# A change to a kernel

A Trainium2 kernel in Tile. Each change is traced through the code before it is run; then its result is given, and at the end why.

## The inputs

From the reference program:

~~~python
kernel_name = 'mk_macaron_d1_jaxref_r4_e3b5d6'
~~~

The reference program's inputs, by name, type and shape:

~~~text
L0_attn_x: float32 [2, 1024, 512]
L0_attn_Wq: float32 [512, 512]
L0_attn_Wk: float32 [512, 512]
L0_attn_Wv: float32 [512, 256]
L0_attn_Wgk1: float32 [512, 16]
L0_attn_Wgk2: float32 [16, 512]
L0_attn_bgk2: float32 [512]
L0_attn_Wg: float32 [512, 256]
L0_attn_Wnorm: float32 [64]
L0_attn_Wo: float32 [256, 512]
L0_ffn_gate_w: float32 [64, 512]
L0_ffn_mask_up_w: float32 [8, 512, 8]
L0_ffn_gate_proj_w: float32 [8, 352, 512]
L0_ffn_up_proj_w: float32 [8, 352, 512]
L0_ffn_down_proj_w: float32 [8, 512, 352]
L0_ffn_inv_map: int32 [8, 8]
~~~

## The kernel

This version passes the check below. Parts that the changes do not touch are left out, as marked.

~~~python
from contextlib import ExitStack, nullcontext
from itertools import chain, islice, repeat
import concourse.bass as bass
import concourse.tile as tile
from concourse import mybir
from concourse._compat import with_exitstack
from concourse.masks import make_identity
F32 = mybir.dt.float32
F32R = mybir.dt.float32r
I32 = mybir.dt.int32
U32 = mybir.dt.uint32
AF = mybir.ActivationFunctionType
ALU = mybir.AluOpType
AX = mybir.AxisListType
PSUM = bass.MemoryType.PSUM
DRAM = bass.MemoryType.DRAM
P = 128
B, L, D = 2, 1024, 512
NT = B * L
NJ = NT // P
KD = D // P
EPS = 1e-5
H, DK, DV, LOW = 4, 128, 64, 16
CH = 64
TA = 256
NBLK = TA // P
NTA = L // TA
GATE_NORM = 16.0
NE, NG, GS, DI = 64, 8, 8, 352
GC = (DI + P - 1) // P
NC = NG * GC
TF = 512
NTT = TF // P
ENDS = (0, NG - 1)
CAP = 1472
TILES = [min(TF, CAP - i) for i in range(0, CAP, TF)]
NYD = len(TILES) * TF
LROW = 32
RING = 5
UNITS = 3
ITEM = UNITS * D
NSTG = 3
NAT = 14
NEG = -3.0e38
TINY = 2.0 ** -126
ORDER = [0, 2, 1, 3]
# ... lines 47 to 62 left out
):
    nc = tc.nc
    glob = ctx.enter_context(tc.tile_pool(name="glob", bufs=1))
    ring = ctx.enter_context(tc.tile_pool(name="ring", bufs=RING))
    stgp = ctx.enter_context(tc.tile_pool(name="stg", bufs=NSTG))
    xnp = ctx.enter_context(tc.tile_pool(name="xnp", bufs=4))
    sml = ctx.enter_context(tc.tile_pool(name="sml", bufs=2))
    dram = ctx.enter_context(tc.tile_pool(name="dram", bufs=1, space=DRAM))
    psm = ctx.enter_context(tc.tile_pool(name="psm", bufs=3, space=PSUM))
    psp = ctx.enter_context(tc.tile_pool(name="psp", bufs=1, space=PSUM))
    def ctile(shape, name, dtype=F32):
        return glob.tile(shape, dtype, tag=name, name=name)
    def dtile(shape, name):
        return dram.tile(shape, F32, tag=name, name=name)
    def pm():
        return psm.tile([P, D], F32, tag="m", name="pm")
    def pp():
        return psp.tile([P, D], F32, tag="p", name="pp")
    def py(i, shape, name):
        return psp.tile(shape, F32, tag=f"y{i}", name=name)
    xr = x.rearrange("b (n p) d -> (b n) p d", p=P)
    outr = out.rearrange("b (n p) d -> (b n) p d", p=P)
    X = [ctile([P, D], f"X{j}") for j in range(NJ)]
    for j in range(NTT):
        (nc.scalar if j % 2 else nc.sync).dma_start(X[j], xr[j])
    nc.scalar.preload_act_table_set("exp_and_others")
    xn_d = [dtile([P, 2, KD, TF], f"xn_d{t}") for t in range(NT // TF)]
    sm_d = [[dtile([P, TF], f"sm_d{h}_{t}") for t in range(NT // TF)] for h in range(2)]
    lrow_d = [dtile([TF, NG, LROW], f"lrow_d{t}") for t in range(NT // TF)]
    xnr_d = dtile([NT, D], "xnr_d")
    list_d = {g: dtile([NT, LROW], f"list_d{g}") for g in range(NG) if g not in ENDS}
    y_d = [dtile([NYD, D], f"y_d{i}") for i in range(2)]
    mt_d = {c: dtile([P, 2 * P], f"mt_d{c}") for c in range(NC) if c // GC in ENDS}
    ident = ctile([P, P], "ident")
    make_identity(nc, ident)
    identr = ctile([P, P], "identr", F32R)
    nc.gpsimd.tensor_copy(identr, ident)
    fold = ctile([P, NE], "fold")
    rmask = ctile([P, 10], "rmask")
    rgroup = ctile([P, 1], "rgroup")
    before = ctile([P, P], "before")
    allones = ctile([P, P], "allones")
    from_end = ctile([P, NJ], "from_end")
    token = ctile([P, NJ], "token")
    sh = ctile([P, NJ, NG], "sh")
    place_f = ctile([P, NJ, NG], "place_f")
    place_i = ctile([P, NJ, NG], "place_i", I32)
    yrow_i = ctile([P, NJ, NG], "yrow_i", I32)
    count = ctile([P, NJ + 1, NG], "count")
    most = ctile([1, 1], "most", I32)
    lrow = ctile([P, NTT, NG, LROW], "lrow", F32R)
    mgw = [ctile([P, D], f"mgw{h}", F32R) for h in range(2)]
    mhalf = ctile([P, NBLK * H], "mhalf")
    nc.gpsimd.memset(mhalf, -0.5)
    class Feeder:
        def __init__(self):
# ... lines 119 to 124 left out
            self.first = {}
            self.last = {}
            self.order = []
            for u, (kind, n, c, _) in enumerate(self.units):
                key = (kind, n, c)
                if key not in self.first:
                    self.first[key] = u
                    self.order.append(key)
                self.last[key] = u
            self.slots = {}
            self.stg = {}
# ... lines 136 to 138 left out
        def load(self):
            u = self.loaded
            if u >= len(self.units) or u - self.split >= NSTG:
                return
            kind, n, c, i = self.units[u]
            src = w_ffn if kind == "f" else w_att
            t = stgp.tile([P, D], F32, tag="stg", name="stg")
            nc.sync.dma_start(t, src[c][:, i * D : (i + 1) * D])
            self.stg[u] = t
            self.loaded += 1
        def step(self):
# ... lines 150 to 158 left out
            if u == self.first[key]:
                self.slots[key] = ring.tile([P, 2 * ITEM], F32R, tag="w", name="w")
# ... lines 161 to 164 left out
            hi = t[:, i * D : (i + 1) * D]
            nc.scalar.copy(hi, s)
            sub = nc.gpsimd if u < UNITS or (u < 15 and i == 2) else nc.vector
            queue = pow_first if sub is nc.gpsimd else norm_first
            with tc.issue_after(queue[0].ins) if u < 15 else nullcontext():
                sub.tensor_tensor(t[:, ITEM + i * D : ITEM + (i + 1) * D], s, hi, ALU.subtract)
            self.split += 1
            return True
        def tick(self, n):
            for _ in range(n):
                if not self.step():
                    break
            for _ in range(NSTG):
                self.load()
        def get(self, kind, n, c):
            key = (kind, n, c)
            while self.split <= self.last[key]:
                assert self.step(), key
            return self.slots[key]
        def retire(self):
            self.retired += 1
# ... lines 186 to 194 left out
    perm = ctile([NE, NE], "perm")
    tables = {"on": False, "set": None, "last": None}
    ORDER_ONLY = mybir.DependencyInfo(mybir.DependencyClass.NoSync, mybir.DependencyReason.DATA)
    def in_order(i):
        if tables["last"] is not None:
            tc.add_manual_dep(i.ins, tables["last"].ins.name, ORDER_ONLY, reason="table order")
        tables["last"] = i
    def act(out, in_, func, **kw):
        if tables["on"]:
            need = "sigmoid_and_others" if func == AF.Sigmoid else "natural_log_exp_and_others"
            if tables["set"] != need:
                in_order(nc.scalar.preload_act_table_set(need))
                tables["set"] = need
        i = nc.scalar.activation(out, in_, func, **kw)
        if tables["on"]:
            in_order(i)
        else:
            tables["last"] = i
    def attention_setup():
        for half in range(2):
            nc.gpsimd.dma_start(wn[half * 64 : half * 64 + 64], wnorm.unsqueeze(1))
        gk1 = stgp.tile([P, D], F32, tag="stg", name="gk1")[:, 0 : KD * LOW]
        gk1 = gk1.rearrange("p (k n) -> p k n", n=LOW)
        nc.gpsimd.dma_start(gk1, wgk1.rearrange("(k p) n -> p k n", p=P))
        nc.gpsimd.memset(gk1s.bitcast(F32), 0.0)
        for q in range(3):
            nc.gpsimd.tensor_copy(gk1s[:, :, q * 32 : q * 32 + LOW], gk1)
        nc.gpsimd.tensor_tensor(gk1s[:, :, 96 : 96 + LOW], gk1, gk1s[:, :, 0:LOW], ALU.subtract)
        gk2 = stgp.tile([P, D], F32, tag="stg", name="gk2")
        nc.gpsimd.memset(gk2, 0.0)
        for q in range(4):
            nc.gpsimd.dma_start(gk2[q * 32 : q * 32 + LOW], wgk2)
        for q in (0, 2):
            nc.gpsimd.dma_start(gk2[q * 32 + LOW : q * 32 + LOW + 1], bgk2.unsqueeze(0))
        nc.gpsimd.tensor_copy(gk2s, gk2)
        nc.gpsimd.tensor_tensor(gk2s[64:96], gk2[64:96], gk2s[64:96], ALU.subtract)
    def mm3(dst, lh, ll, rh, rl, start, stop):
        nc.tensor.matmul(dst, lh, rh, start=start, stop=False)
        nc.tensor.matmul(dst, lh, rl, start=False, stop=False)
        nc.tensor.matmul(dst, ll, rh, start=False, stop=stop)
    def layernorm_stats(js, after=None):
        n = len(js)
        st = sml.tile([P, n, 6], F32, tag="ln_st", name="ln_st")
        mv = sml.tile([P, n, 2], F32, tag="ln_mv", name="ln_mv")
        for i, j in enumerate(js):
            st_i = nc.vector.bn_stats(st[:, i], X[j])
            if after is not None:
                tc.add_manual_dep(st_i.ins, after.ins.name, ORDER_ONLY, reason="norm order")
            nc.vector.bn_aggr(mv[:, i], st[:, i])
        ve = sml.tile([P, n], F32, tag="ln_ve", name="ln_ve")
        nc.vector.tensor_scalar(ve, mv[:, :, 1], EPS, None, ALU.add)
        rstd = sml.tile([P, n], F32, tag="ln_rstd", name="ln_rstd")
        pow_end[0] = nc.gpsimd.tensor_tensor(rstd, ve, mhalf[:, :n], ALU.pow)
        return mv, rstd
    def normed_T(j, i, mv, rstd, xh, xl, ps, r, keep=False):
        xn = rt.tile([P, D], F32, tag="b2", name="xn", bufs=2)
# ... lines 251 to 261 left out
    rt = ctx.enter_context(tc.tile_pool(name="rt", bufs=1))
    def router_setup(setup, gw, idx_i):
        def stile(shape, name, dtype=F32):
            return setup.tile(shape, dtype, tag=name, name=name)
# ... lines 266 to 299 left out
    def list_setup():
# ... lines 301 to 308 left out
        ti = rt.tile([P, 2, NJ], I32, tag="ti", name="ti")
# ... lines 310 to 313 left out
    def rows_setup():
        for h in range(2):
            raw = stgp.tile([P, D], F32, tag="stg", name="raw")
            nc.gpsimd.dma_start(raw, mask_up4[h])
            nc.gpsimd.tensor_copy(mgw[h], raw)
            nc.gpsimd.tensor_tensor(raw, raw, mgw[h], ALU.subtract)
            nc.gpsimd.tensor_scalar(raw, raw, rmask[:, 9:10], None, ALU.mult)
            nc.gpsimd.tensor_scalar(mgw[h], mgw[h], rmask[:, 8:9], None, ALU.mult)
            nc.gpsimd.tensor_tensor(mgw[h], mgw[h], raw, ALU.add)
        zero = stgp.tile([P, D], F32, tag="stg", name="zero")
        nc.gpsimd.memset(zero, 0.0)
# ... lines 325 to 327 left out
    def prep(t, res, alloc, each=False):
        js = range(t * NTT, (t + 1) * NTT)
        xh = xnp.tile([P, KD, TF], F32R, tag="xn", name="xh")
        xl = xnp.tile([P, KD, TF], F32R, tag="xn", name="xl")
        res["xn"] = (xh, xl)
        stats = None if each else layernorm_stats(js, prep_end[0])
        yield
        for i, j in enumerate(js):
            mv, rstd = layernorm_stats([j]) if each else stats
            normed_T(j, i, mv, rstd, xh, xl, pm() if each else alloc(), 0 if each else i, True)
            yield
        nc.sync.dma_start(xn_d[t][:, 0], xh.bitcast(F32))
        nc.sync.dma_start(xn_d[t][:, 1], xl.bitcast(F32))
        pl = alloc()
        for n, xx in enumerate((xh, xl)):
            for k in range(KD):
                nc.tensor.matmul(
                    pl, gws[:, k].rearrange("p a e -> p (a e)"), xx[:, k],
                    start=(n == 0 and k == 0), stop=(n == 1 and k == KD - 1),
                )
        lgT = rt.tile([P, TF], F32, tag="b2", name="lgT", bufs=2)
        nc.scalar.copy(lgT, pl)
        yield
        pl = alloc()[:, 0 : NTT * NE].rearrange("p (i e) -> p i e", e=NE)
        for i in range(NTT):
            nc.tensor.matmul(pl[:, i], lgT[:, i * P : (i + 1) * P], fold, start=True, stop=True)
        lg = rt.tile([P, NTT, NE], F32, tag="lg", name="lg")
        nc.vector.tensor_copy(lg, pl)
        yield
        mx = sml.tile([P, NTT, 8], F32, tag="mx", name="mx")
        rest = rt.tile([P, NTT, NE], F32, tag="rest", name="rest")
# ... lines 359 to 361 left out
        ex = rt.tile([P, NTT, NE], F32, tag="ex", name="ex")
        nc.vector.tensor_tensor(ex, lg, mx[:, :, 0:1].to_broadcast([P, NTT, NE]), ALU.subtract)
        act(ex, ex, AF.Exp)
        yield
        ssum = sml.tile([P, NTT], F32, tag="ssum", name="ssum")
        nc.vector.tensor_reduce(ssum, ex, AX.X, ALU.add)
        rsum = sml.tile([P, NTT], F32, tag="rsum", name="rsum")
# ... lines 369 to 372 left out
        nc.vector.scalar_tensor_tensor(ex, ex, TINY, ex, ALU.is_ge, ALU.mult)
        yield
        pw = alloc()[0:NE]
        for i in range(NTT):
            nc.tensor.transpose(pw[:, i * P : (i + 1) * P], ex[:, i], ident)
        wT = rt.tile([NE, TF], F32, tag="b2", name="wT", bufs=2)
        nc.scalar.copy(wT, pw)
        yield
        pf = alloc()[:, 0 : NTT * NE].rearrange("p (i e) -> p i e", e=NE)
        for i in range(NTT):
            nc.tensor.matmul(pf[:, i], wT[:, i * P : (i + 1) * P], perm, start=True, stop=True)
        fl = rt.tile([P, NTT * NG, GS], F32, tag="lg", name="fl")
        nc.vector.tensor_copy(fl, pf.rearrange("p i (g s) -> p (i g) s", s=GS))
        es = rt.tile([P, NTT * NG, GS], F32, tag="rest", name="es")
        act(es, fl, AF.Exp)
        sc = sml.tile([P, NTT * NG], F32, tag="sc", name="sc")
# ... lines 389 to 391 left out
        )
        shp = [P, NTT * NG, GS]
        nc.vector.scalar_tensor_tensor(es, fl, 0.0, es, ALU.not_equal, ALU.mult)
        gs = sml.tile([P, NTT * NG], F32, tag="gs", name="gs")
        nc.vector.tensor_reduce(gs, es, AX.X, ALU.add)
        em = sml.tile([P, NTT * NG], F32, tag="em", name="em")
        nc.vector.tensor_scalar(em, gs, 0.0, None, ALU.is_equal)
        nc.vector.tensor_tensor(es, es, em.unsqueeze(2).to_broadcast(shp), ALU.add)
        nc.vector.scalar_tensor_tensor(gs, em, float(GS), gs, ALU.mult, ALU.add)
        nc.vector.reciprocal(gs, gs)
        nc.vector.tensor_tensor(es, es, gs.unsqueeze(2).to_broadcast(shp), ALU.mult)
        lr3 = lrow.rearrange("p i g c -> p (i g) c")
        nc.vector.tensor_copy(lr3[:, :, 0:GS], es)
        prep_end[0] = nc.vector.tensor_tensor(
            lr3[:, :, GS : 2 * GS], es, lr3[:, :, 0:GS], ALU.subtract
        )
        nc.gpsimd.tensor_copy(lr3[:, :, 2 * GS : 3 * GS], lr3[:, :, 0:GS])
        yield
        for h in range(2):
            ph = alloc()
            for i in range(NTT):
                nc.tensor.matmul(
                    ph[:, i * P : (i + 1) * P],
                    lrow[:, i, 4 * h : 4 * h + 4].rearrange("p g c -> p (g c)"), identr,
                    start=True, stop=True,
                )
            if h == 0:
                sm = res["sm"] = rt.tile([P, TF], F32R, tag="sm", name="sm", bufs=2)
            else:
                sm = rt.tile([P, TF], F32, tag="b2", name="sm", bufs=2)
            nc.scalar.copy(sm, ph)
            nc.sync.dma_start(sm_d[h][t], sm.bitcast(F32))
            yield
    def place(t, alloc):
        o = ORDER.index(t) * NTT
        blk = slice(t * NTT, (t + 1) * NTT)
        sel = sml.tile([P, NTT, NG], F32, tag="sel", name="sel")
        nc.vector.tensor_scalar(sel, sh[:, blk], 0.0, None, ALU.is_gt)
        nc.gpsimd.tensor_copy(
            lrow[:, :, :, 3 * GS], token[:, blk].unsqueeze(2).to_broadcast([P, NTT, NG])
        )
        nc.sync.dma_start(
            lrow_d[t].rearrange("(i p) g c -> p i (g c)", p=P),
            lrow.bitcast(F32).rearrange("p i g c -> p i (g c)"),
        )
        pc = alloc()[:, 0 : 2 * NTT * NG].rearrange("p (a i g) -> p a i g", a=2, g=NG)
        for a, m in enumerate((before, allones)):
            nc.tensor.matmul(pc[:, a], m, sel, start=True, stop=True)
        yield
        for i in range(NTT):
            nc.vector.tensor_tensor(count[:, o + i + 1], count[:, o + i], pc[:, 1, i], ALU.add)
        un = sml.tile([P, NTT, NG], F32, tag="un", name="un")
        nc.vector.scalar_tensor_tensor(
            un, sel, 0.0, from_end[:, o : o + NTT].unsqueeze(2).to_broadcast([P, NTT, NG]),
            ALU.is_equal, ALU.mult,
        )
        nc.vector.tensor_tensor(un, un, count[:, o : o + NTT], ALU.add)
        nc.vector.tensor_tensor(place_f[:, blk], un, pc[:, 0], ALU.add)
        nc.vector.tensor_copy(place_i[:, blk], place_f[:, blk])
        nc.vector.tensor_scalar(un, place_f[:, blk], float(CAP), None, ALU.min)
        nc.vector.tensor_copy(yrow_i[:, blk], un)
        if t == ORDER[-1]:
            mf = sml.tile([1, 1], F32, tag="mf", name="mf")
            nc.vector.tensor_reduce(mf, count[0:1, NJ, 1 : NG - 1], AX.X, ALU.max)
            nc.vector.tensor_copy(most, mf)
        yield
        for i in range(NTT):
            to_list(1, t * NTT + i, lrow.bitcast(F32)[:, i, 1])
            yield
    def to_list(g, j, rows):
        nc.gpsimd.indirect_dma_start(
            out=list_d[g][:, :],
            out_offset=bass.IndirectOffsetOnAxis(ap=place_i[:, j, g : g + 1], axis=0),
            in_=rows, in_offset=None,
        )
    def ffn(n, res0, filler, last):
        first = n == 0
        with ExitStack() as es:
            kr = es.enter_context(tc.tile_pool(name=f"kr{n}", bufs=2, reuse_waits="tile"))
            kf = es.enter_context(tc.tile_pool(name=f"kf{n}", bufs=2, reuse_waits="tile"))
            fill = []
            def slot():
                for it, k in fill:
                    for _ in range(k):
                        next(it, None)
            def drain():
                for it, _ in fill:
                    for _ in it:
                        pass
            pend = []
            steps = [0]
            def chunk(w, nt, xh, xl, mt=None, sm=None):
                wk = w.rearrange("p (h u) -> p h u", h=2)
                si = steps[0]
                steps[0] += 1
                s = slice(0, nt)
                for half in range(2):
                    ps = py(2 * si + half, [P, D], "pgu") if first and si < 2 else pm()
                    ps = ps[:, s]
                    for k in range(KD):
                        o = k * 256 + half * P
                        mm3(
                            ps, wk[:, 0, o : o + P], wk[:, 1, o : o + P], xh[:, k, s], xl[:, k, s],
                            k == 0, mt is None and k == KD - 1,
                        )
                    if mt is not None:
                        nc.tensor.matmul(
                            ps, mt[:, half * P : half * P + P], sm, start=False, stop=True
                        )
                    if half == 0:
                        a = kf.tile([P, TF], F32, tag="a", name="a")
                        act(a[:, s], ps, AF.Sigmoid)
                        nc.vector.tensor_tensor(a[:, s], a[:, s], ps, ALU.mult)
                    else:
                        nc.vector.tensor_tensor(a[:, s], a[:, s], ps, ALU.mult)
                        ah = kr.tile([P, TF], F32R, tag="ah", name="ah")
                        nc.scalar.copy(ah[:, s], a[:, s])
                        al = kr.tile([P, TF], F32R, tag="al", name="al")
                        nc.vector.tensor_tensor(al[:, s], a[:, s], ah[:, s], ALU.subtract)
                    slot()
                return ah, al
            def down():
                if not pend:
                    return
                c, w, nt, ah, al, d, retire, end = pend.pop()
# ... lines 517 to 519 left out
                for b in range(NTT):
                    s = slice(b * P, min(nt, (b + 1) * P))
                    mm3(
                        d["y"][b][0 : s.stop - s.start], ah[:, s], al[:, s], w[:, 2 * D : 3 * D],
# ... lines 524 to 529 left out
            def run(c, nt, d, mt, retire, end):
                w = feeder.get("f", n, c)
                ah, al = chunk(w, nt, d["xn"][0], d["xn"][1], mt, d.get("sm"))
                down()
                pend.append((c, w, nt, ah, al, d, retire, end))
                slot()
                if c % GC == GC - 1:
                    drain()
                feeder.tick(UNITS)
            def load_mu(kd, h):
                t = [kd.tile([P, D], F32R, tag=f"mu_{a}", name=f"mu_{a}", bufs=1) for a in "hl"]
                src = mu[:, :, h * 32 : h * 32 + 32].rearrange("p k (g s) -> p k g s", s=GS)
                hi, lo = (v.rearrange("p (k g q s) -> p k g q s", g=4, q=4, s=GS) for v in t)
                for q in range(4):
                    nc.vector.tensor_copy(hi[:, :, :, q], src)
                    nc.vector.tensor_tensor(lo[:, :, :, q], src, hi[:, :, :, q], ALU.subtract)
                return t
            def make_mt(kd, c, mus, w):
                g = (c // GC) % 4
                pt = (pm() if c < GC else pp())[:, 0 : 2 * P]
                for i, (a, half) in enumerate(((0, 0), (0, 1), (1, 0))):
                    for k in range(KD):
                        nc.tensor.matmul(
                            pt, mus[a][:, k * P : (k + 1) * P],
                            w[:, half * ITEM + k * 256 : half * ITEM + k * 256 + 256],
                            start=(i == 0 and k == 0), stop=(i == 2 and k == KD - 1),
                        )
                hi = kd.tile([P, TF], F32R, tag="lm", name="mth")[:, 0 : 2 * P]
                nc.scalar.copy(hi, pt)
                lo = kf.tile([P, D], F32, tag="row", name="mtl", bufs=4)[:, 0 : 2 * P]
                nc.vector.tensor_tensor(lo, pt, hi, ALU.subtract)
                nc.vector.tensor_scalar(lo, lo, rmask[:, 4 + g : 5 + g], None, ALU.mult)
                mt = kr.tile([P, 2 * P], F32R, tag="mt", name="mt", bufs=GC)
                nc.vector.scalar_tensor_tensor(mt, hi, rmask[:, g : g + 1], lo, ALU.mult, ALU.add)
                nc.sync.dma_start(mt_d[c], mt.bitcast(F32))
                return mt
            def load_mt(c):
                mt = kr.tile([P, 2 * P], F32R, tag="mt", name="mt", bufs=GC)
                nc.sync.dma_start(mt.bitcast(F32), mt_d[c])
                return mt
            def load_tile(t, h):
                xh = xnp.tile([P, KD, TF], F32R, tag="xn", name="xh")
                xl = xnp.tile([P, KD, TF], F32R, tag="xn", name="xl")
                nc.sync.dma_start(xh.bitcast(F32), xn_d[t][:, 0])
                nc.sync.dma_start(xl.bitcast(F32), xn_d[t][:, 1])
                sm = rt.tile([P, TF], F32R, tag="sm", name="sm", bufs=2)
                nc.sync.dma_start(sm.bitcast(F32), sm_d[h][t])
                return {"xn": (xh, xl), "sm": sm}
            def add_dense(g, t):
                def end(y):
                    for b in range(NTT):
                        j = t * NTT + b
                        nc.vector.scalar_tensor_tensor(
                            X[j], y[b], sh[:, j, g : g + 1], X[j], ALU.mult, ALU.add
                        )
                        if g == ENDS[-1]:
                            last(j)
                return end
            def load_list(g, t):
                d = {}
                for i in range(NTT):
                    j = t * NTT + i
                    if i == 0:
                        lr = kr.tile([P, NTT, LROW], F32, tag="lr", name="lr")
                        nc.sync.dma_start(
                            lr, lrow_d[t].rearrange("(i p) g c -> g p i c", p=P)[g]
                        )
                    to_list(g, j, lr[:, i])
                    yield
            def lists(g):
                for t in ORDER:
                    yield from load_list(g, t)
            def bring(g, j, d, ks):
                h, q = divmod(g, 4)
                nt = TILES[j]
                lt = rt.tile([P, TF], F32R, tag="sm", name="lt", bufs=2)
                l4 = lt.bitcast(F32).rearrange("p (b c) -> p b c", c=P)
                nc.gpsimd.memset(lt.bitcast(F32), 0.0)
                nc.sync.dma_start(
                    l4[:, :, q * LROW : q * LROW + LROW],
                    list_d[g][j * TF : (j + 1) * TF].rearrange("(b p) c -> p b c", p=P),
                )
                ids = sml.tile([P, NTT], I32, tag="ids", name="ids")
                nc.vector.tensor_copy(ids, l4[:, :, q * LROW + 3 * GS])
                xr = {}
                def gather(b):
                    xr[b] = kf.tile([P, D], F32, tag="row", name="xr", bufs=4)
                    nc.gpsimd.indirect_dma_start(
                        out=xr[b][:, :], out_offset=None, in_=xnr_d[:, :],
                        in_offset=bass.IndirectOffsetOnAxis(ap=ids[:, b : b + 1], axis=0),
                    )
                def masked(b):
                    ps = pp()
                    nc.tensor.matmul(ps, lm[:, b * P : (b + 1) * P], mgw[h], start=True, stop=True)
                    nc.vector.tensor_tensor(xr[b], xr[b], ps, ALU.add)
                def turn(b):
                    s = slice(b * P, min(nt, (b + 1) * P))
                    m = s.stop - s.start
                    pt = pp().rearrange("p (k s) -> p k s", k=KD)
                    for k in range(KD):
                        nc.tensor.transpose(
                            pt[:, k, 0:m], xr[b][0:m, k * P : (k + 1) * P], ident[0:m, 0:m]
                        )
                    nc.scalar.copy(xh[:, :, s], pt[:, :, 0:m])
                    nc.vector.tensor_tensor(xl[:, :, s], pt[:, :, 0:m], xh[:, :, s], ALU.subtract)
                yield
                gather(0)
                gather(1)
                pl = pp()
                for b in range(NTT):
                    nc.tensor.matmul(
                        pl[:, b * P : (b + 1) * P], lt[:, b * P : (b + 1) * P], identr,
                        start=True, stop=True,
                    )
                lm = ks.tile([P, TF], F32R, tag="lm", name="lm")
                nc.scalar.copy(lm, pl)
                xh = xnp.tile([P, KD, TF], F32R, tag="xn", name="xh")
                xl = xnp.tile([P, KD, TF], F32R, tag="xn", name="xl")
                d["xn"] = (xh, xl)
                yield
                yield
                masked(0)
                gather(2)
                yield
                for b in range(NTT):
                    turn(b)
                    if b + 1 < NTT:
                        masked(b + 1)
                    if b + 3 < NTT:
                        gather(b + 3)
                    yield
            def store_y(g, j):
                def end(y):
                    for b in range(NTT):
                        r = j * TF + b * P
                        m = min(P, TILES[j] - b * P)
                        yb = kf.tile([P, D], F32, tag="yb", name="yb", bufs=NTT)
                        nc.scalar.copy(yb[0:m], y[b][0:m])
                        nc.sync.dma_start(y_d[g % 2][r : r + m], yb[0:m])
                return end
            def add_list(g):
                todo = []
                for t in ORDER:
                    for i in range(NTT):
                        j = t * NTT + i
                        yg = kf.tile([P, D], F32, tag="row", name="yg", bufs=4)
                        nc.gpsimd.indirect_dma_start(
                            out=yg[:, :], out_offset=None, in_=y_d[g % 2][:, :],
                            in_offset=bass.IndirectOffsetOnAxis(ap=yrow_i[:, j, g : g + 1], axis=0),
                        )
                        todo.append((j, yg))
                        if len(todo) > 2:
                            add(g, *todo.pop(0))
                        yield
                while todo:
                    add(g, *todo.pop(0))
                    yield
            def add(g, j, yg):
                nc.vector.scalar_tensor_tensor(
                    X[j], yg, sh[:, j, g : g + 1], X[j], ALU.mult, ALU.add
                )
            def overflow():
                TO = 2 * P
                with tc.If(nc.values_load(most[0:1, 0:1], min_val=0, max_val=NT) > CAP), \
                        tc.tile_pool(name=f"ov{n}", bufs=1) as ov:
                    so = ov.tile([P, NJ, NG], F32, name="so")
                    nc.vector.scalar_tensor_tensor(so, place_f, float(CAP), sh, ALU.is_ge, ALU.mult)
                    w = ov.tile([P, ITEM], F32, name="w")
                    mc = ov.tile([P, KD, P], F32, name="mc")
                    mt = ov.tile([P, 2 * P], F32, name="mt")
                    rows = ov.tile([P, 1], F32, name="rows")
                    xs, xl = (
                        [
                            kf.tile([P, D], F32, tag=tag, name="xo", bufs=4)
# ... lines 704 to 708 left out
                    sm = rt.tile([P, TF], F32, tag="b2", name="sm", bufs=2)[:, 0:TO]
                    a = kf.tile([P, TF], F32, tag="a", name="a")[:, 0:TO]
                    for c in range(GC, NC - GC):
                        g = c // GC
                        h, q = divmod(g, 4)
                        if c % GC == 0:
                            nc.vector.tensor_scalar(
                                rows, rgroup, float(q), rmask[:, 8:9], ALU.is_equal, ALU.mult
                            )
                            v = mc.rearrange("p k (g q s) -> p k g q s", q=4, s=GS)
                            for q in range(4):
                                nc.vector.tensor_copy(
                                    v[:, :, :, q],
                                    mu[:, :, h * 32 : h * 32 + 32].rearrange("p k (g s) -> p k g s", s=GS),
                                )
                        nc.sync.dma_start(w, w_ffn[c])
                        pt = pm()[:, 0 : 2 * P]
                        for k in range(KD):
                            nc.tensor.matmul(
                                pt, mc[:, k], w[:, k * 256 : k * 256 + 256],
                                start=k == 0, stop=k == KD - 1,
                            )
                        nc.vector.tensor_scalar(mt, pt, rows, None, ALU.mult)
                        for i in range(NT // TO):
                            t, o = divmod(i * TO, TF)
                            nc.sync.dma_start(sm, sm_d[h][t][:, o : o + TO])
                            for k in range(2):
                                xk = slice(2 * k, 2 * k + 2)
                                nc.sync.dma_start(xs[k], xn_d[t][:, 0, xk, o : o + TO])
                                nc.sync.dma_start(xl[k], xn_d[t][:, 1, xk, o : o + TO])
                                nc.vector.tensor_tensor(xs[k], xs[k], xl[k], ALU.add)
                            for half in range(2):
                                ps = pm()[:, 0:TO]
                                for k in range(KD):
                                    nc.tensor.matmul(
                                        ps, w[:, k * 256 + half * P : k * 256 + half * P + P],
                                        xs[k // 2][:, k % 2], start=k == 0, stop=False,
                                    )
                                nc.tensor.matmul(
                                    ps, mt[:, half * P : half * P + P], sm, start=False, stop=True
                                )
                                if half == 0:
                                    nc.scalar.activation(a, ps, AF.Sigmoid)
                                nc.vector.tensor_tensor(a, a, ps, ALU.mult)
                            for b in range(TO // P):
                                j = (t * TF + o) // P + b
                                y = pp()
                                nc.tensor.matmul(
                                    y, a[:, b * P : (b + 1) * P], w[:, 2 * D : 3 * D],
                                    start=True, stop=True,
                                )
                                nc.vector.scalar_tensor_tensor(
                                    X[j], y, so[:, j, g : g + 1], X[j], ALU.mult, ALU.add
                                )
            sparse = [(g, j) for g in range(1, NG - 1) for j in range(len(TILES))]
            data = dict(res0)
            ks_stack = ExitStack()
            ks = ks_stack.enter_context(tc.tile_pool(name=f"ks{n}", bufs=2, reuse_waits="tile"))
            if first:
                with tc.issue_after(norm_first[0].ins):
                    mus = load_mu(ks, 0)
            mts = {}
            listed = lists(2)
            for i, t in enumerate(ORDER):
                d, data = data, {}
                del fill[:]
                if i == 0:
                    fill.append((place(t, pp), 2))
                if i + 1 < len(ORDER):
                    fill.append((chain(prep(ORDER[i + 1], data, pp), place(ORDER[i + 1], pp)), 2))
                else:
                    fill.append((bring(1, 0, data, ks), 1))
                if i:
                    fill.append((islice(listed, NTT if i < 3 else None), 1))
                for c in range(GC):
                    if first and i == 0:
                        mts[c] = make_mt(ks, c, mus, feeder.get("f", n, c))
                        for j in range(ORDER[c + 1] * NTT, (ORDER[c + 1] + 1) * NTT):
                            nc.sync.dma_start(X[j], xr[j])
                    elif i == 0:
                        mts[c] = load_mt(c)
                    if first and i == 1 and c == 0:
                        with tc.issue_after(pow_end[0].ins):
                            rows_setup()
                    run(c, TF, d, mts[c], i == len(ORDER) - 1, add_dense(0, t))
            for i, (g, j) in enumerate(sparse):
                d, data = data, {}
                del fill[:]
                if i + 1 < len(sparse):
                    fill.append((bring(*sparse[i + 1], data, ks), 1))
                if j == 0:
                    added = chain(repeat(None, 4), add_list(g - 1) if g > 1 else iter(()))
                    listed = lists(g + 2) if g + 2 < NG - 1 else iter(())
                fill.append((islice(added, 9 if j < 2 else None), 1))
                fill.append((islice(listed, 6 if j < 2 else None), 1))
                if first and (g, j) == (1, 1):
                    with tc.issue_after(pow_end[0].ins):
                        attention_setup()
                if i == len(sparse) - 1:
                    data = load_tile(ORDER[0], 1)
                for c in range(GC):
                    run(g * GC + c, TILES[j], d, None, j == len(TILES) - 1, store_y(g, j))
            ks_stack.close()
            overflow()
            g = NG - 1
            if first:
                kd = es.enter_context(tc.tile_pool(name="kd1", bufs=1, reuse_waits="tile"))
                mus = load_mu(kd, 1)
            added = chain(repeat(None, 4), add_list(g - 1))
            for i, t in enumerate(ORDER):
                d, data = data, {}
                del fill[:]
                fill.append((added, 2))
                if i + 1 < len(ORDER):
                    data = load_tile(ORDER[i + 1], 1)
                else:
                    fill.append((filler, 1))
                for c in range(GC):
                    if i == 0:
                        cc = g * GC + c
                        mts[c] = make_mt(kd, cc, mus, feeder.get("f", n, cc)) if first else load_mt(cc)
                    run(g * GC + c, TF, d, mts[c], i == len(ORDER) - 1, add_dense(g, t))
            down()
    groups = [(b, g) for g in range(NTA) for b in range(B)]
    def blocks(n):
        b, g = groups[n]
        return [(b * L + g * TA) // P + i for i in range(NBLK)]
    atiles = {}
    def front(n):
        js = blocks(n)
        mv, rstd = layernorm_stats(js)
        xt = xnp.tile([P, 2, KD, TA], F32R, tag="xn", name="xt")
        d = atiles[n] = {"xt": xt}
        yield
        for i, j in enumerate(js):
            normed_T(j, i, mv, rstd, xt[:, 0], xt[:, 1], pm(), i)
            yield
        pr = pm()[:, 0:TA]
        for half in range(2):
            for k in range(KD):
                nc.tensor.matmul(
                    pr, gk1s[:, k], xt[:, half, k],
                    start=(half == 0 and k == 0), stop=(half == 1 and k == KD - 1),
                )
        lr = sml.tile([P, TA], F32R, tag="lr", name="lr")
        nc.scalar.activation(lr, pr, AF.Identity, bias=ones)
        nc.vector.tensor_tensor(lr[32:64], pr[32:64], lr[32:64], ALU.subtract)
        d["lr"] = lr
        yield
    def attention(filler):
        with ExitStack() as es:
            aw = es.enter_context(tc.tile_pool(name="aw", bufs=1, reuse_waits="tile"))
            ka = es.enter_context(tc.tile_pool(name="ka", bufs=2, reuse_waits="tile"))
            cmask = aw.tile([P, P], F32, tag="cmask", name="cmask")
            nc.gpsimd.memset(cmask, 1.0)
            nc.gpsimd.affine_select(
                out=cmask, in_=cmask, compare_op=ALU.is_ge, fill=0.0, base=0,
                pattern=[[1, P]], channel_multiplier=-1,
            )
            reset = aw.tile([P, TA // CH, CH], F32, tag="reset", name="reset")
# ... lines 869 to 871 left out
            at_sb = [aw.tile([P, NBLK, P], F32, tag=f"at{i}", name=f"at{i}") for i in range(2)]
            off_sb = [aw.tile([P, NBLK, 2], F32, tag=f"off{i}", name=f"off{i}") for i in range(2)]
# ... lines 874 to 876 left out
            def unit(u):
                w = feeder.get("a", 0, u // UNITS)
                o = (u % UNITS) * D
                return w[:, o : o + D], w[:, ITEM + o : ITEM + o + D]
# ... lines 881 to 884 left out
            def kt_(name, tag, bufs, shape=(P, TA)):
                return ka.tile(list(shape), F32, tag=tag, name=name, bufs=bufs)
            def zgates(m):
                n, h = divmod(m, H)
                pz = pm()[:, 0:TA]
                nc.tensor.matmul(
                    pz, gk2s[:, h * DK : (h + 1) * DK], atiles[n]["lr"], start=True, stop=True
                )
                ta = kt_("ta", "ta", 2)
# ... lines 894 to 939 left out
            def gate(n):
                d = atiles[n]
                sg = kt_("sg", "sg", 1, (P, NBLK, H * DV))
                act(sg, d["sg"], AF.Sigmoid)
                nc.vector.tensor_tensor(d["sg"], d["sg"], sg, ALU.mult)
# ... lines 945 to 1002 left out
            def norm(n):
                t = atiles[n]
                po = t["o"].rearrange("p i d -> p (i d)")
                sq = rt.tile([P, D], F32, tag="b2", name="sq", bufs=2)
                nc.scalar.activation(sq, po, AF.Square)
                ms = sml.tile([P, NBLK * H], F32, tag="ms", name="ms")
                nc.vector.tensor_reduce(ms, sq.rearrange("p (a d) -> p a d", d=DV), AX.X, ALU.add)
                nc.vector.tensor_scalar(ms, ms, 1.0 / DV, EPS, ALU.mult, ALU.add)
                r = sml.tile([P, NBLK * H], F32, tag="rs", name="rs")
# ... lines 1012 to 1020 left out
            def outT(n):
                t = atiles[n]
                pt = py(2, [P, D], "pot") if n == nn - 1 else pm()
                pt = pt.rearrange("p (i a s) -> p i a s", i=NBLK, a=2)
                for i in range(NBLK):
                    for a in range(2):
                        nc.tensor.transpose(pt[:, i, a], t["sg"][:, i, a * P : (a + 1) * P], ident)
                oh = ka.tile([P, NBLK, 2, P], F32R, tag="oh", name="oh", bufs=1)
                ol = ka.tile([P, NBLK, 2, P], F32R, tag="ol", name="ol", bufs=1)
                nc.scalar.copy(oh, pt)
                nc.vector.tensor_tensor(ol, pt, oh, ALU.subtract)
                t["oh"], t["ol"] = oh, ol
            def proj(n, i):
                t = atiles[n]
                ps = pm() if n < nn - 1 else (pp(), py(3, [P, D], "pproj"))[i]
                for a in range(2):
                    wh, wl = unit(12 + a)
                    mm3(ps, t["oh"][:, i, a], t["ol"][:, i, a], wh, wl, a == 0, a == 1)
                j = blocks(n)[i]
                nc.vector.tensor_tensor(X[j], X[j], ps, ALU.add)
# ... lines 1041 to 1043 left out
            def adv(n, k):
                if n < nn:
                    if n not in fr:
                        fr[n] = front(n)
                    for _ in range(k):
                        next(fr[n], None)
# ... lines 1050 to 1106 left out
    with tc.tile_pool(name="setup", bufs=1, reuse_waits="tile") as setup:
        gw = setup.tile([P, KD, NE], F32, tag="gw", name="gw")
        nc.scalar.dma_start(gw, gate_wT.rearrange("(k p) e -> p k e", p=P))
        nc.scalar.dma_start(mu, mask_upT.rearrange("(k p) e -> p k e", p=P))
        idx_i = setup.tile([NE, NE], I32, tag="idx_i", name="idx_i")
        nc.scalar.dma_start(idx_i, inv_map.rearrange("g s -> (g s)").partition_broadcast(NE))
        pre = prep(ORDER[0], res, pp, True)
        for _ in range(1 + NTT):
# ... lines 1115 to 1119 left out
        for _ in pre:
# ... lines 1121 to 1125 left out
def kernel(**inputs):
# ... lines 1127 to 1130 left out
    def chunks_T(w):
        return w.reshape(NC, P, KD, P).transpose(0, 3, 2, 1)
    def rows(w):
        return w.reshape(-1, P, w.shape[1]).transpose(1, 0, 2)
    def columns(w):
        return np.concatenate([w, np.zeros((NG, GC * P - DI, D), w.dtype)], axis=1)
# ... lines 1137 to 1147 left out
    layout = {
# ... lines 1149 to 1157 left out
        "mask_up4": np.tile(
# ... lines 1159 to 1163 left out
    arrays, args = {}, []
    for name, v in layout.items():
        v = np.ascontiguousarray(v)
        arrays[f"in_{name}"] = v
        args.append(
            nc.dram_tensor(f"in_{name}", v.shape, mybir.dt.from_np(v.dtype), kind="ExternalInput").ap()
        )
    out = nc.dram_tensor("out_x", (B, L, D), F32, kind="ExternalOutput").ap()
# ... lines 1172 to 1176 left out
~~~

## The check

Each version is built for the chip and then run in the instruction-level simulator with its race detector on. The run must end, and the outputs must be finite and agree with the reference within bounds. A version can fail by a data race, a semaphore race, a deadlock, NaN or inf, wrong values, a read of memory that it has not written, or a refusal by the build. The simulator fills memory that was never written with NaN and refuses most reads of bytes that still belong to an earlier tile. Tile gives a tile its slot at its first write; tiles of one tag take their slots in the order in which the code first writes them, while other ready work may be reordered; a deadlock over slots is found when the kernel is built.

## Change 1, to the kernel above

~~~diff
--- before.py
+++ after.py
@@ -464,7 +464,10 @@
             out_offset=bass.IndirectOffsetOnAxis(ap=place_i[:, j, g : g + 1], axis=0),
             in_=rows, in_offset=None,
         )
-    def ffn(n, res0, filler, last):
+    def ffn(*args):
+        with tc.manual_schedule(engines={mybir.EngineType.Pool}):
+            ffn_body(*args)
+    def ffn_body(n, res0, filler, last):
         first = n == 0
         with ExitStack() as es:
             kr = es.enter_context(tc.tile_pool(name=f"kr{n}", bufs=2, reuse_waits="tile"))
@@ -597,8 +600,13 @@
                     to_list(g, j, lr[:, i])
                     yield
             def lists(g):
-                for t in ORDER:
-                    yield from load_list(g, t)
+                for i, _ in enumerate(chain.from_iterable(load_list(g, t) for t in ORDER)):
+                    yield
+                    if i % 6 == 0:
+                        yield
+                    elif i % 6 == 1:
+                        yield
+                        yield
             def bring(g, j, d, ks):
                 h, q = divmod(g, 4)
                 nt = TILES[j]
@@ -779,7 +787,7 @@
                 else:
                     fill.append((bring(1, 0, data, ks), 1))
                 if i:
-                    fill.append((islice(listed, NTT if i < 3 else None), 1))
+                    fill.append((islice(listed, 6 if i < 3 else None), 1))
                 for c in range(GC):
                     if first and i == 0:
                         mts[c] = make_mt(ks, c, mus, feeder.get("f", n, c))
@@ -800,7 +808,7 @@
                     added = chain(repeat(None, 4), add_list(g - 1) if g > 1 else iter(()))
                     listed = lists(g + 2) if g + 2 < NG - 1 else iter(())
                 fill.append((islice(added, 9 if j < 2 else None), 1))
-                fill.append((islice(listed, 6 if j < 2 else None), 1))
+                fill.append((islice(listed, 9 if j < 2 else None), 1))
                 if first and (g, j) == (1, 1):
                     with tc.issue_after(pow_end[0].ins):
                         attention_setup()
~~~

### Trace

1. The hunks, in order.
 - `ffn(*args)` wraps `ffn_body` in `tc.manual_schedule(engines={mybir.EngineType.Pool})`. Pool instructions traced inside keep the order of the code. These include Pool DMAs, pow, memsets and subs. Tags touched through that order include "row", "lr", "stg", "w" and "sm".
 - `lists(g)` gets extra yields after items with `i % 6` of 0 and 1. It touches tag "lr" and `list_d[g]`.
 - The dense fill takes 6 steps of `listed` instead of `NTT` = 4.
 - The sparse fill takes 9 steps instead of 6.

2. Sparse listing counts. Each `run` calls `slot()` twice in `chunk` and once after `down()`, so a tile of GC = 3 chunks has 9 slots. Six items now cost 6 + 1 + 2 = 9 yields. At j=0, 9 steps cover items 0..5, and at j=1 items 6..11. At j=2 items 12..15 take 4 + 1 + 2 = 7 steps, and `drain()` finishes the iterator. All 16 blocks are listed before `bring(g + 2, 0, ...)`, which is first traced during tile (g+1, 2). The count closes.

3. Dense listing counts. Could a block be listed before its `place`?
 - At i=1, six steps give item 0, an extra, item 1, two extras, item 2: only ORDER[0].
 - At i=2, six steps give items 3, 4, 5, 6, an extra, 7: ORDER[0] and ORDER[1], both placed during i=0.
 - At i=3, the rest is items 8..15, for ORDER[2] and ORDER[3]. ORDER[3] was placed during i=2, because `drain()` ends that chain.
 Each `lr` load happens at its own block's item 0, after that `lrow_d[t]` was written. No early read arises.

4. Tag "row", 4 slots, with Pool in code order. Does a gather wait on a later Pool instruction? Take tile j=1 for g > 1.
 - In slot 2, `gather(0)` and `gather(1)` join two live `yg`, which fills all 4 slots. The next `yg` waits for `add` of the oldest `yg`, a VectorE instruction fed by its own earlier gather.
 - In slot 4, `gather(2)` likewise waits for an `add` traced slightly later, or for `turn(0)`.
 - `turn(0)` needs `xr[0]`, `masked(0)` and the "p" bank, all fed by earlier Pool work.
 VectorE and TensorE are not in the set of engines, so these can move ahead. No cycle here.

5. Tag "stg", `NSTG` = 3. Its first writers are the feeder loads on `nc.sync`, and `raw`, `zero`, `gk1`, `gk2` on Pool. With units still left, as here, `load` stops only when `u - self.split >= NSTG`, so after a tick three loaded, unsplit units own all three slots. A Pool tile of this tag then needs the split of one of them. What does that split need?

6. The ring has `RING` = 5 slots of 3 units each. A slot is freed once the last use of its chunk is done, which the `retire` argument marks. Part of `step` and `down` is left out, but the physical limit of five "w" tiles holds however they count.
 - Chunks 0..2 are used through all four dense tiles, so at most chunks 0..4 fit, which is units 0..14.
 - At i=3, `down()` pops the preceding chunk. Chunk 0 goes in the run of c=1, chunk 1 in c=2, chunk 2 in the run of (1,0) c=0.
 - Each tick splits 3 units: 15 to 18, 21, 24. After that the ring holds chunks 3..7, full.
 - The same tick's three `load()` calls stage units 24, 25, 26, which belong to chunk 8.

7. At tile (1,1), the code traces `attention_setup()` before the chunks of that tile. Its first "stg" tile is `gk1`, written by `nc.gpsimd.dma_start(gk1, ...)`. Units 24..26 were written earlier in the tag's order and hold the three slots. So `gk1` waits for unit 24 to be read by `nc.scalar.copy(hi, s)` and by the sub, on VectorE since u >= 15.
 `hi` lies in the ring tile of chunk 8. That tile needs a ring slot, and the earliest to come free is that of chunk 3.

8. When is chunk 3 free? It belongs to g=1 and is read by tiles (1,0), (1,1) and (1,2). The last read, in (1,2), is fed by `data` from `bring(1, 2, ...)`.
 That generator is put in `fill` at (1,1), but its body runs in `slot()`, after `attention_setup()` has been traced. Its Pool instructions are `nc.gpsimd.memset(lt.bitcast(F32), 0.0)` and the `indirect_dma_start` gathers into `xr[b]`. The transposes of `xr[b]` write `xh` and `xl`, so the matmuls of (1,2) cannot run without them.

9. Chaining this under the new Pool order:
 - the `gk1` DMA waits for a "stg" slot, hence for the split of unit 24;
 - that split waits for the ring slot of chunk 3;
 - chunk 3 waits for tile (1,2);
 - tile (1,2) waits for the memset and gathers of `bring(1, 2)`;
 - those stand behind the `gk1` DMA on Pool.
 The loop closes. Before the change, the scheduler could place those gathers ahead of `gk1`, as `issue_after(pow_end[0].ins)` only sets a lower bound. `manual_schedule` takes that freedom away.

10. Does another "stg" slot come free by some other route? Units 25 and 26 are also in chunk 8, so all three slots hang on the same ring tile. Tiles (1,0) and (1,1) finish with earlier data, but they do not release chunk 3. If `step` traced further splits ahead of the ring, the write of chunk 8 would still need the same physical slot. No escape is seen.

11. `rows_setup` at i=1, briefly. With 12 units split by then, `raw` waits on unit 12, a VectorE sub into the free fifth ring slot, which is harmless. With 15 split, `raw` would wait on chunk 0, which is held until i=3 behind the later Pool pows of `prep`. The prologue is left out, so this earlier cycle is only possible.

12. Weighing: the listing counts and the "row" tag hold, and no data is read early. The cycle through `gk1`, the ring and `bring(1, 2)` follows from slot counts on every schedule that keeps Pool in code order. The forecast is a deadlock over slots, found when the kernel is built.

Verdict before the run: it deadlocks (chance of passing: 9 in 100).

### Result

The version deadlocked.

~~~text
DeadlockException: Deadlock detected!
Tile w_2548 (needed by I-2549, InstTensorCopy from kernel.py::166) is waiting for a slot of tag 'w' (without tag= or offset=, a tile's tag is its name) of pool 'ring' (bufs=5); all of that tag's slots are held by w_1019, w_1757, w_1849, w_1942, w_859.
Tile lr_2397 (needed by I-2398, InstDMACopy from kernel.py::597) is waiting for a slot of tag 'lr' (without tag= or offset=, a tile's tag is its name) of pool 'kr0' (bufs=2); all of that tag's slots are held by lr_2093, lr_2299.
Tile gk1_2115 (needed by I-2116, InstDMACopy from kernel.py::218) is waiting for a slot of tag 'stg' of pool 'stg' (bufs=3); all of that tag's slots are held by stg_1949, stg_1951, stg_1953.
If the tiles on a line above must be live at the same time, raise bufs= for their tag or give some of them another tag.
  line 1180, in kernel: with tile.TileContext(nc) as tc:
~~~

## Trying a fix

Step 9 found this cycle: gk1_2115 lacks a "stg" slot (stg_1949, stg_1951, stg_1953), w_2548 is chunk 8 and w_859 likely chunk 3. A repair must trace the setup once no Pool work behind it feeds the ring release: tile (2,0), where chunk 5's pending down() suffices.

~~~diff
--- before.py
+++ after.py
@@ -810,5 +810,5 @@
                 fill.append((islice(added, 9 if j < 2 else None), 1))
                 fill.append((islice(listed, 9 if j < 2 else None), 1))
-                if first and (g, j) == (1, 1):
+                if first and (g, j) == (2, 0):
                     with tc.issue_after(pow_end[0].ins):
                         attention_setup()
~~~

At (2,0), chunks 8 and 9 have replaced 3 and 4, and "stg" holds units of chunk 10. Their split needs chunk 5, whose last chunk matmuls are traced and whose down() needs no later Pool work. Both gk1 and gk2 then get slots, still long before front() reads gk1s. The risk is a left-out retirement rule or another slot cycle in Pool order, such as over "row", that this one hid; rows_setup is absent from the message. Chance of passing: 77 in 100.

The patched version passed the check.

The pass confirms that tracing `attention_setup()` at `(2, 0)` breaks the circle; the patched version was not run on a chip. It cures the fault with the Pool order and new listing yields kept. It gives up the setup's earlier place at `(1, 1)`. The chunk counts of the forecast and of this try lean on partly left-out `step` and `down` lines. The try's "must" is too strict: another tag or more slots for the setup's tiles could also break the circle, though neither was run. `rows_setup()` also takes "stg" tiles on Pool and stays sensitive to where it is traced.

## Why change 1 failed

In a fixed engine order, an instruction that waits for a slot must not need work traced behind it on that engine to free the slot. The rule comes from the code, slot counts plus the order that `manual_schedule` keeps, and the run bears it out. Before the change, the scheduler was free to place the gathers of `bring(1, 2)` ahead of the setup, whose `issue_after` is only a lower bound.

On a chip. The build stops while the instructions are being ordered, so no program exists and nothing reaches a chip.

The trace in hindsight. The forecast of a deadlock was right, and steps 6 to 9 decided it. One detail of step 8 is wrong without harm: the transposes of `xr[b]` write `pt`, and `nc.scalar.copy` and a VectorE subtract write `xh` and `xl` from it.

Step 6 leaned on partly left-out `step` and `down`; the holders in the message support its count. Steps 9 and 12 took the strict order of `manual_schedule` from its name, and the message bears that out. The earlier cycle that step 11 left possible did not occur: the message lists no `raw` waiting, and the patched version passed with the Pool order kept and `rows_setup` in place. The `lr` wait was not foreseen; its readers are `to_list` calls on Pool, so it is a consequence.

To carry over. When a change fixes one engine's order, check each instruction on it that waits for a slot: whether the slot's release needs work traced later on that same engine, following the chain through every pool between them.
